# A change to a kernel

A Trainium2 kernel in raw Bass. Each change is traced through the code before it is run; then its result is given, and at the end why.

## The inputs

From the reference program:

~~~python
kernel_name = 'mk_perceiver_d1_seqx_r2_a2e981'
~~~

The reference program's inputs, by name, type and shape:

~~~text
x: float32 [2, 128, 2048]
ctx_4096: float32 [2, 2048, 2048]
L0_xattn_x1_scale: float32 [1]
L0_xattn_x1_zp: float32 [1]
L0_xattn_x2_scale: float32 [1]
L0_xattn_x2_zp: float32 [1]
L0_attn_attn_qkvw: float32 [2048, 6144]
L0_attn_attn_qkvb: float32 [6144]
L0_attn_attn_ow: float32 [2048, 2048]
L0_attn_attn_ob: float32 [2048]
L0_ffn_W_base: float32 [2048, 2048]
L0_ffn_b_base: float32 [2048]
L0_ffn_W_router: float32 [8, 2048]
L0_ffn_A: float32 [8, 16, 2048]
L0_ffn_B: float32 [8, 2048, 16]
~~~

## The kernel

This version passes the check below. Parts that the changes do not touch are left out, as marked.

~~~python
import concourse.bass as bass
from concourse import mybir
from contextlib import ExitStack
B, T, D = 2, 128, 2048
P = 128
HEADS, HD = 32, 64
EXPERTS, RANK = 8, 16
LORA_SCALING = 32.0 / RANK
EPS = 1e-5
KT = D // P
COLS = 512
CH = D // COLS
PIECES = 4
KP = KT // PIECES
PIECE = KP * COLS
GROUPS = 4
TILES = 4
AW = EXPERTS * RANK + EXPERTS
SCALE = HD ** -0.5
ROUND = 1.5 * 2.0 ** 23
QMAX, QMID = 255.0, 128.0
CTX_PIECES = B * CH * PIECES
OW0, BASE0, LORA = 12, 16, 17
WEIGHT_CHUNKS = 21
def perceiver_layer(nc, x_in, ctx_pieces, quant_in, qkv_pieces, qk_bias_in, v_bias_in, ow_pieces, ob_in,
                    base_pieces, base_bias_in, aw_pieces, expert_b_in, out):
    fp32, f32r, bf16, u32 = mybir.dt.float32, mybir.dt.float32r, mybir.dt.bfloat16, mybir.dt.uint32
    ALU = mybir.AluOpType
    ACT = mybir.ActivationFunctionType
    AX = mybir.AxisListType
    ctx = ExitStack()
    with ctx:
        def sb(name, shape, dt=fp32):
            return ctx.enter_context(nc.sbuf_tensor(name, shape, dt))
        def sem(name):
            return ctx.enter_context(nc.semaphore(name))
        x = sb("x", [P, B, D])
        xT_hi = sb("xT_hi", [P, KT, B * T], f32r)
        xT_lo = sb("xT_lo", [P, KT, B * T], f32r)
        attT_hi = sb("attT_hi", [P, KT, B * T], f32r)
        attT_lo = sb("attT_lo", [P, KT, B * T], f32r)
        raw = sb("raw", [P, PIECES, PIECE])
        w_hi = sb("w_hi", [P, PIECES, PIECE], f32r)
        w_lo = sb("w_lo", [P, PIECES, PIECE], f32r)
        group = sb("group", [P, 3, 1024])
        qT = group[:, 0, :].rearrange("p (t n) -> p t n", t=TILES)
        kT = group[:, 1, :].rearrange("p (t n) -> p t n", t=TILES)
        v = group[:, 2, :].rearrange("p (b n) -> p b n", b=B)
        xn = group[:, 0:2, :].rearrange("p a n -> p (a n)")
        xq = group[:, 2, :].bitcast(bf16)
        soft = sb("soft", [P, 4, COLS])
        probs = soft[:, 0:2, :]
        probsT = soft[:, 2:4, :]
        xqT = soft[:, :, :].rearrange("p a n -> p (a n)").bitcast(bf16).rearrange(
            "p (b k t) -> p b k t", b=B, k=KT)
        h_part = soft[:, 0, :]
        h = soft[:, 1, :]
        hwT = soft[:, 2, 0:B * T].rearrange("p (b t) -> p b t", b=B)
        rows = sb("rows", [P, 2, D])
        ctx_q = rows[:, :, :].rearrange("p a n -> p (a n)").bitcast(bf16).rearrange(
            "p (s n) -> p s n", s=PIECES)
        expert_b = rows[:, 1, :]
        col_term = sb("col_term", [P, COLS])
        ident = sb("ident", [P, P])
        ident_bf = sb("ident_bf", [P, P], bf16)
        ones_bf = sb("ones_bf", [P, P], bf16)
        qk_bias = sb("qk_bias", [P, 2 * KT])
        quant = sb("quant", [P, 4])
        inv_s1, inv_s2, off1, off2, s12, col_scale, off12 = (sb(n, [P, 1]) for n in (
            "inv_s1", "inv_s2", "off1", "off2", "s12", "col_scale", "off12"))
        row_term = sb("row_term", [P, B])
        row_sum = sb("row_sum", [P, B])
        stats = sb("stats", [P, B, CH, 6])
        mean_var = sb("mean_var", [P, B, 2])
        var_eps, root, inv_root, better, rstd, xq_scale, xq_bias = (sb(n, [P, B]) for n in (
            "var_eps", "root", "inv_root", "better", "rstd", "xq_scale", "xq_bias"))
        row_max, neg_max, exp_sum, inv_sum = (sb(n, [P, 4, TILES]) for n in (
            "row_max", "neg_max", "exp_sum", "inv_sum"))
        expert_ids = sb("expert_ids", [P, EXPERTS])
        top_prob, route_exp, route_prob, one_hot, combine = (sb(n, [P, B, EXPERTS]) for n in (
            "top_prob", "route_exp", "route_prob", "one_hot", "combine"))
        top_id = sb("top_id", [P, B, EXPERTS], u32)
        top_idf = sb("top_idf", [P, B, EXPERTS])
        route_max, route_sum, route_inv, top2_sum, top2_inv = (sb(n, [P, B]) for n in (
            "route_max", "route_sum", "route_inv", "top2_sum", "top2_inv"))
        top2_weight = sb("top2_weight", [P, B, 2])
        ps = ctx.enter_context(nc.psum_tensor("ps", [P, 8, COLS], fp32))
        SET_A, SET_B = 0, 2
        SCORES, PROBST, ATT = 4, 6, 7
        x_in_done = [sem(f"x_in_done{b}") for b in range(B)]
        quant_in_done = sem("quant_in_done")
        qk_bias_done = sem("qk_bias_done")
        ctx_in = [sem(f"ctx_in{j}") for j in range(PIECES)]
        weights_in = [sem(f"weights_in{j}") for j in range(PIECES)]
        row_in = [sem(f"row_in{i}") for i in range(2)]
        constants = sem("constants")
        ident_zero = sem("ident_zero")
        setup = sem("setup")
        quant_ready = sem("quant_ready")
        root_arg, root_done = sem("root_arg"), sem("root_done")
        xq_affine = sem("xq_affine")
        xq_scaled = sem("xq_scaled")
        xq_ready = sem("xq_ready")
        xq_summed = sem("xq_summed")
        xq_turned = sem("xq_turned")
        xqT_ready = sem("xqT_ready")
        ctx_scaled = sem("ctx_scaled")
        ctx_rounded = sem("ctx_rounded")
        ctx_quantised = sem("ctx_quantised")
        ctx_used = sem("ctx_used")
        col_ready = sem("col_ready")
        x1_sum = sem("x1_sum")
        x1_ready = sem("x1_ready")
        x1_stats = sem("x1_stats")
        normalised = sem("normalised")
        xn_turned = sem("xn_turned")
        xT_hi_ready = sem("xT_hi_ready")
        xT_ready = sem("xT_ready")
        w_hi_ready = sem("w_hi_ready")
        w_ready = sem("w_ready")
        w_used = sem("w_used")
        m0_done = sem("m0_done")
        qk_stored = sem("qk_stored")
        v_stored = sem("v_stored")
        scored = sem("scored")
        max_ready, neg_max_ready = sem("max_ready"), sem("neg_max_ready")
        exp_ready = sem("exp_ready")
        inv_sum_ready = sem("inv_sum_ready")
        probs_ready = sem("probs_ready")
        probs_turned = sem("probs_turned")
        probsT_ready = sem("probsT_ready")
        att_done = sem("att_done")
        att_hi_ready = sem("att_hi_ready")
        att_ready = sem("att_ready")
        bias_added = sem("bias_added")
        x2_ready = sem("x2_ready")
        x2_stats = sem("x2_stats")
        h_part_ready = sem("h_part_ready")
        h_ready = sem("h_ready")
        route_exps = sem("route_exps")
        route_arg = sem("route_arg")
        route = sem("route")
        hw_ready = sem("hw_ready")
        hw_turned = sem("hw_turned")
        hwT_ready = sem("hwT_ready")
        out_summed = sem("out_summed")
        out_ready = sem("out_ready")
        stored = sem("stored")
        block = ctx.enter_context(nc.Block())
        def columns(n):
            return bass.ds(n * COLS, COLS)
        @block.sync
        def _(sp):
            sp.dma_start(quant[:, :], quant_in.partition_broadcast(P)).then_inc(quant_in_done, 16)
            sp.dma_start(x[:, 0, :], x_in[0, :, :]).then_inc(x_in_done[0], 16)
            def ctx_piece(c, j, first=False):
                if not first:
                    sp.wait_ge(ctx_quantised, (c - 1) * PIECES + j + 1)
                sp.dma_start(raw[:, j, :], ctx_pieces[c, j, :, :]).then_inc(ctx_in[j], 16)
            for j in range(PIECES):
                ctx_piece(0, j, first=True)
            sp.dma_start(x[:, 1, :], x_in[1, :, :]).then_inc(x_in_done[1], 16)
            sp.dma_start(qk_bias[:, :], qk_bias_in).then_inc(qk_bias_done, 16)
            with sp.Fori(1, B * CH) as c:
                for j in range(PIECES):
                    ctx_piece(c, j)
            def weight_piece(source, c, w, j):
                sp.wait_ge(w_ready, (w - 1) * PIECES + j + 1)
                width = source.shape[-1]
                sp.dma_start(raw[:, j, 0:width], source[c, j, :, :]).then_inc(weights_in[j], 16)
            for j in range(PIECES):
                sp.wait_ge(ctx_quantised, CTX_PIECES - PIECES + j + 1)
                sp.dma_start(raw[:, j, :], qkv_pieces[0, j, :, :]).then_inc(weights_in[j], 16)
            with sp.Fori(1, OW0) as c:
                for j in range(PIECES):
                    weight_piece(qkv_pieces, c, c, j)
            with sp.Fori(0, CH) as c:
                for j in range(PIECES):
                    weight_piece(ow_pieces, c, c + OW0, j)
            for j in range(PIECES):
                weight_piece(base_pieces, 0, BASE0, j)
            for j in range(PIECES):
                weight_piece(aw_pieces, 0, LORA, j)
            with sp.Fori(1, CH) as c:
                for j in range(PIECES):
                    weight_piece(base_pieces, c, c + LORA, j)
            for c in range(CH):
                for b in range(B):
                    sp.wait_ge(out_ready, 2 * c + b + 1)
                    sp.dma_start(out[b, :, c * COLS:(c + 1) * COLS], x[:, b, c * COLS:(c + 1) * COLS])\
                      .then_inc(stored, 16)
            sp.wait_ge(stored, 16 * CH * B)
        @block.gpsimd
        def _(pool):
            pool.memset(ident_bf[:, :], 0.0).then_inc(ident_zero, 1)
            pool.memset(ident[:, :], 0.0).then_inc(ident_zero, 1)
            pool.memset(ones_bf[:, :], 1.0).then_inc(constants, 1)
            for e in range(EXPERTS):
                ins = pool.memset(expert_ids[:, e:e + 1], float(e))
            ins.then_inc(constants, 1)
            pool.wait_ge(ident_zero, 2)
            for m in (ident_bf, ident):
                pool.affine_select(out=m[:, :], in_=m[:, :], compare_op=ALU.not_equal, fill=1.0, base=0,
                                   pattern=[[-1, P]], channel_multiplier=1).then_inc(constants, 1)
            pool.wait_ge(ctx_used, CTX_PIECES)
            pool.dma_start(rows[:, 0, :], v_bias_in.partition_broadcast(P)).then_inc(row_in[0], 16)
            pool.dma_start(rows[:, 1, :], ob_in.partition_broadcast(P)).then_inc(row_in[1], 16)
            pool.wait_ge(row_in[1], 16)
            for b in range(B):
                pool.wait_ge(normalised, b + 1)
                pool.tensor_tensor(x[:, b, :], x[:, b, :], rows[:, 1, :], ALU.add).then_inc(bias_added, 1)
            pool.wait_ge(bias_added, B)
            pool.dma_start(expert_b, expert_b_in).then_inc(row_in[1], 16)
            pool.wait_ge(v_stored, GROUPS)
            pool.dma_start(rows[:, 0, :], base_bias_in.partition_broadcast(P)).then_inc(row_in[0], 16)
            pool.wait_ge(row_in[0], 32)
            for b in range(B):
                pool.wait_ge(normalised, B + b + 1)
                pool.tensor_tensor(x[:, b, :], x[:, b, :], rows[:, 0, :], ALU.add).then_inc(bias_added, 1)
        @block.scalar
        def _(act):
            def ln_root(k, b):
                act.wait_ge(root_arg, k)
                act.activation(root[:, b:b + 1], var_eps[:, b:b + 1], ACT.Sqrt).then_inc(root_done, 1)
            def xq_scale_shift(b):
                act.wait_ge(xq_affine, b + 1)
                if b:
                    act.wait_ge(xq_summed, b)
                act.activation(xn, x[:, b, :], ACT.Identity, scale=xq_scale[:, b:b + 1],
                               bias=xq_bias[:, b:b + 1]).then_inc(xq_scaled, 1)
            def xq_sums(b):
                act.wait_ge(xq_ready, b + 1)
                act.activation(xn, xq, ACT.Copy, accum_out=row_sum[:, b:b + 1]).then_inc(xq_summed, 1)
            def xq_copies(b):
                for i in range(2):
                    act.wait_ge(xq_turned, 2 * b + i + 1)
                    act.activation(xqT[:, b, 8 * i:8 * i + 8, :].rearrange("p k t -> p (k t)"),
                                   ps[:, 4 + 2 * b + i, :].bitcast(bf16), ACT.Copy).then_inc(xqT_ready, 1)
            def ctx_scale(c, j):
                act.wait_ge(ctx_in[j], 16 * (c + 1))
                act.activation(raw[:, j, :], raw[:, j, :], ACT.Identity, scale=inv_s2[:, 0:1],
                               bias=quant[:, 3:4]).then_inc(ctx_scaled, 1)
            def ctx_columns(b, n):
                c = b * CH + n
                act.wait_ge(ctx_used, PIECES * (c + 1))
                if not (b == 0 and isinstance(n, int) and n == 0):
                    act.wait_ge(x1_sum, c)
                act.activation(col_term[:, :], ps[:, bass.ds(2 * n + 1, 1), :].rearrange("p a n -> p (a n)"),
                               ACT.Identity, scale=col_scale[:, 0:1],
                               bias=row_term[:, b:b + 1]).then_inc(col_ready, 1)
            def xT_round(k, b):
                for i in range(4):
                    act.wait_ge(xn_turned, k + i + 1)
                    act.activation(xT_hi[:, 4 * i:4 * i + 4, b * T:(b + 1) * T],
                                   ps[:, 4 + i, :].rearrange("p (k t) -> p k t", k=4), ACT.Copy)\
                       .then_inc(xT_hi_ready, 1)
            def ctx_chunk(b, n):
                ctx_scale(b * CH + n, 0)
                ctx_scale(b * CH + n, 1)
                ctx_columns(b, n - 1)
                ctx_scale(b * CH + n, 2)
                ctx_scale(b * CH + n, 3)
            ln_root(1, 0)
            xq_scale_shift(0)
            ctx_scale(0, 0)
            xq_copies(0)
            for j in range(1, PIECES):
                ctx_scale(0, j)
            xq_sums(0)
            ln_root(2, 1)
            ctx_scale(1, 0)
            ctx_scale(1, 1)
            xq_scale_shift(1)
            act.wait_ge(quant_ready, 2)
            ctx_columns(0, 0)
            ctx_scale(1, 2)
            ctx_scale(1, 3)
            xq_sums(1)
            xq_copies(1)
            with act.Fori(2, CH) as n:
                ctx_chunk(0, n)
            act.wait_ge(quant_ready, 3)
            ctx_scale(CH, 0)
            ctx_scale(CH, 1)
            ctx_columns(0, CH - 1)
            ctx_scale(CH, 2)
            ctx_scale(CH, 3)
            ln_root(3, 0)
            ctx_chunk(1, 1)
            xT_round(0, 0)
            with act.Fori(2, CH) as n:
                ctx_chunk(1, n)
            def split(w, j, used=None, width=PIECE):
                act.wait_ge(weights_in[j], 16 * (w + 1))
                if used is not None:
                    act.wait_ge(w_used, used)
                if width == PIECE:
                    dst, src = w_hi[:, j, :], raw[:, j, :]
                else:
                    dst = w_hi[:, j, 0:2 * width].rearrange("p (k c) -> p k c", k=KP)[:, :, 0:AW]
                    src = raw[:, j, 0:width].rearrange("p (k c) -> p k c", k=KP)
                act.activation(dst, src, ACT.Copy).then_inc(w_hi_ready, 1)
            def split_next(w, j):
                split(w + 1, j, PIECES * w + j + 1)
            def store_qk(which, g, w, guard=None):
                act.wait_ge(w_used, PIECES * (w + 1))
                if guard is not None:
                    act.wait_ge(*guard)
                dst, first = (qT, SET_A) if which == 0 else (kT, SET_B)
                for t in range(TILES):
                    ins = act.activation(dst[:, t, :], ps[:, first + t // 2, 256 * (t % 2):256 * (t % 2) + 256],
                                         ACT.Identity, bias=qk_bias[:, bass.ds(which * KT + g * TILES + t, 1)])
                ins.then_inc(qk_stored, 1)
            def exps(g, q):
                act.wait_ge(neg_max_ready, 4 * g + q + 1)
                if q >= 2:
                    act.wait_ge(probs_turned, 4 * g + q - 1)
                for t in range(TILES):
                    ins = act.activation(probs[:, q % 2, t * T:(t + 1) * T],
                                         ps[:, SCORES + q % 2, t * T:(t + 1) * T], ACT.Exp, scale=SCALE,
                                         bias=neg_max[:, q, t:t + 1], accum_out=exp_sum[:, q, t:t + 1])
                ins.then_inc(exp_ready, 1)
            def copy_probsT(g, q):
                act.wait_ge(probs_turned, 4 * g + q + 1)
                if q >= 2:
                    act.wait_ge(att_done, 2 * g + 1)
                act.activation(probsT[:, q % 2, :], ps[:, PROBST, :], ACT.Copy).then_inc(probsT_ready, 1)
            def att_round(g, b):
                act.wait_ge(att_done, 2 * g + b + 1)
                act.activation(attT_hi[:, bass.ds(g * TILES, TILES), b * T:(b + 1) * T],
                               ps[:, ATT, :].rearrange("p (t n) -> p t n", t=TILES), ACT.Copy)\
                   .then_inc(att_hi_ready, 1)
            split(0, 0)
            ctx_columns(1, CH - 1)
            split(0, 1)
            ln_root(4, 1)
            split(0, 2)
            split(0, 3)
            xT_round(4, 1)
            act.wait_ge(qk_bias_done, 16)
            for j in range(PIECES):
                split_next(0, j)
            for j in range(PIECES - 1):
                split_next(1, j)
            store_qk(0, 0, 1, (xn_turned, 8))
            split_next(1, 3)
            for j in range(PIECES - 1):
                split_next(2, j)
            store_qk(1, 0, 2)
            split_next(2, 3)
            def attention_1(g, w):
                exps(g, 0)
                exps(g, 1)
                split_next(w, 0)
                copy_probsT(g, 0)
                exps(g, 2)
                split_next(w, 1)
                copy_probsT(g, 1)
                exps(g, 3)
                split_next(w, 2)
                att_round(g, 0)
                copy_probsT(g, 2)
            with act.Fori(1, GROUPS) as g:
                wq = 3 * g
                attention_1(g - 1, wq)
                store_qk(0, g, wq, (scored, 4 * g))
                split_next(wq, 3)
                copy_probsT(g - 1, 3)
                split_next(wq + 1, 0)
                att_round(g - 1, 1)
                split_next(wq + 1, 1)
                split_next(wq + 1, 2)
                store_qk(1, g, wq + 1)
                split_next(wq + 1, 3)
                for j in range(PIECES):
                    split_next(wq + 2, j)
            attention_1(GROUPS - 1, OW0)
            copy_probsT(GROUPS - 1, 3)
            att_round(GROUPS - 1, 1)
            split(OW0 + 1, 3, PIECES * OW0 + 6)
            for w in (OW0 + 1, OW0 + 2):
                for j in range(PIECES):
                    split_next(w, j)
            ln_root(5, 0)
# ... lines 385 to 408 left out
        def _(dve):
            steps = [0]
            def step(ins):
                steps[0] += 1
                ins.then_inc(setup, 1)
                dve.wait_ge(setup, steps[0])
            def ln_start(k, b):
                step(dve.bn_aggr(mean_var[:, b, :], stats[:, b, :, :].rearrange("p c s -> p (c s)")))
                dve.tensor_scalar(var_eps[:, b:b + 1], mean_var[:, b, 1:2], EPS, None, ALU.add)\
                   .then_inc(root_arg, 1)
            def ln_finish(k, b):
                dve.wait_ge(root_done, k)
                s = slice(b, b + 1)
                step(dve.reciprocal(inv_root[:, s], root[:, s]))
                step(dve.tensor_scalar(better[:, s], var_eps[:, s], inv_root[:, s], root[:, s], ALU.mult, ALU.add))
                step(dve.tensor_scalar(better[:, s], better[:, s], 0.5, None, ALU.mult))
                step(dve.reciprocal(rstd[:, s], better[:, s]))
            def normalise(b):
                dve.tensor_scalar(xn, x[:, b, :], mean_var[:, b, 0:1], rstd[:, b:b + 1], ALU.subtract, ALU.mult)\
                   .then_inc(normalised, 1)
            def quant_terms():
                dve.wait_ge(quant_in_done, 16)
                dve.reciprocal(inv_s1[:, :], quant[:, 0:1])
                dve.tensor_scalar(off1[:, :], quant[:, 1:2], -1.0, QMID, ALU.mult, ALU.add)
                dve.tensor_scalar(off2[:, :], quant[:, 3:4], -1.0, QMID, ALU.mult, ALU.add)
                step(dve.tensor_tensor(s12[:, :], quant[:, 0:1], quant[:, 2:3], ALU.mult))
                step(dve.tensor_tensor(off12[:, :], s12[:, :], off2[:, :], ALU.mult))
                dve.tensor_tensor(col_scale[:, :], s12[:, :], off1[:, :], ALU.mult)
                dve.reciprocal(inv_s2[:, :], quant[:, 2:3]).then_inc(quant_ready, 1)
            def to_integers(dst, a):
                return dve.tensor_scalar(dst, a, ROUND, ROUND + QMID, ALU.add, ALU.subtract)
            def cut(a):
                return dve.tensor_scalar(a, a, -QMID, QMAX - QMID, ALU.max, ALU.min)
            def ln1_start(b):
                dve.wait_ge(x_in_done[b], 16)
                for n in range(CH):
                    ins = dve.bn_stats(stats[:, b, n, :], x[:, b, n * COLS:(n + 1) * COLS])
                step(ins)
                ln_start(b + 1, b)
            def ln1_affine(b):
                ln_finish(b + 1, b)
                s = slice(b, b + 1)
                step(dve.tensor_scalar(xq_scale[:, s], rstd[:, s], inv_s1[:, 0:1], None, ALU.mult))
                step(dve.tensor_scalar(xq_bias[:, s], xq_scale[:, s], mean_var[:, b, 0:1], -1.0, ALU.mult, ALU.mult))
                dve.tensor_scalar(xq_bias[:, s], xq_bias[:, s], quant[:, 1:2], None, ALU.add).then_inc(xq_affine, 1)
            def ln1_quantise(b):
                dve.wait_ge(xq_scaled, b + 1)
                if b:
                    dve.wait_ge(xq_turned, 2)
                step(to_integers(xq, xn))
                cut(xq).then_inc(xq_ready, 1)
            quant_terms()
            ln1_start(0)
            ln1_affine(0)
            ln1_quantise(0)
            def ctx_round(c, j, first):
                dve.wait_ge(ctx_scaled, PIECES * c + j + 1)
                if not first:
                    dve.wait_ge(ctx_used, PIECES * (c - 1) + j + 1)
                to_integers(ctx_q[:, j, :], raw[:, j, :]).then_inc(ctx_rounded, 1)
            def ctx_cut(c, j):
                dve.wait_ge(ctx_rounded, PIECES * c + j + 1)
                cut(ctx_q[:, j, :]).then_inc(ctx_quantised, 1)
            def ctx_pair(c, j, first=False):
                ctx_round(c, j, first)
                ctx_round(c, j + 1, first)
                ctx_cut(c, j)
                ctx_cut(c, j + 1)
            def x1_update(b, n):
                c = b * CH + n
                dve.wait_ge(col_ready, c + 1)
                dve.scalar_tensor_tensor(out=col_term[:, :],
                                         in0=ps[:, bass.ds(2 * n, 1), :].rearrange("p a n -> p (a n)"),
                                         scalar=s12[:, 0:1], in1=col_term[:, :], op0=ALU.mult, op1=ALU.add)\
                   .then_inc(x1_sum, 1)
                dve.wait_ge(x1_sum, c + 1)
                dve.tensor_tensor(x[:, b, columns(n)], x[:, b, columns(n)], col_term[:, :], ALU.add)\
                   .then_inc(x1_ready, 1)
                dve.wait_ge(x1_ready, c + 1)
                dve.bn_stats(stats[:, b, bass.ds(n, 1), :].rearrange("p a s -> p (a s)"), x[:, b, columns(n)])\
                   .then_inc(x1_stats, 1)
            def row_terms(b):
                dve.wait_ge(xq_summed, b + 1)
                step(dve.tensor_scalar(row_term[:, b:b + 1], off1[:, :], float(D), row_sum[:, b:b + 1],
                                       ALU.mult, ALU.add))
                dve.tensor_scalar(row_term[:, b:b + 1], row_term[:, b:b + 1], off12[:, 0:1], None,
                                  ALU.mult).then_inc(quant_ready, 1)
            def ctx_chunk(b, n):
                ctx_pair(b * CH + n, 0)
                x1_update(b, n - 1)
                ctx_pair(b * CH + n, 2)
            ctx_pair(0, 0, first=True)
            ctx_pair(0, 2, first=True)
            row_terms(0)
            ln1_start(1)
            ctx_pair(1, 0)
            ln1_affine(1)
            x1_update(0, 0)
            ctx_pair(1, 2)
            ln1_quantise(1)
            row_terms(1)
            with dve.Fori(2, CH) as n:
                ctx_chunk(0, n)
            ctx_pair(CH, 0)
            x1_update(0, CH - 1)
            dve.wait_ge(x1_stats, CH)
            ln_start(3, 0)
            ctx_pair(CH, 2)
            ln_finish(3, 0)
            dve.wait_ge(xq_turned, 2 * B)
            normalise(0)
            def xT_rest(k, b):
                for i in range(4):
                    dve.wait_ge(xT_hi_ready, k + i + 1)
                    part = xT_hi[:, 4 * i:4 * i + 4, b * T:(b + 1) * T].bitcast(fp32)
                    dve.tensor_tensor(xT_lo[:, 4 * i:4 * i + 4, b * T:(b + 1) * T],
                                      ps[:, 4 + i, :].rearrange("p (k t) -> p k t", k=4), part,
                                      ALU.subtract).then_inc(xT_ready, 1)
            ctx_chunk(1, 1)
            xT_rest(0, 0)
            with dve.Fori(2, CH) as n:
                ctx_chunk(1, n)
            def split(w, j, width=PIECE):
                dve.wait_ge(w_hi_ready, PIECES * w + j + 1)
                if width == PIECE:
                    dst, src, hi = w_lo[:, j, :], raw[:, j, :], w_hi[:, j, :].bitcast(fp32)
                else:
                    both = w_hi[:, j, 0:2 * width].rearrange("p (k c) -> p k c", k=KP)
                    dst, hi = both[:, :, AW:2 * AW], both[:, :, 0:AW].bitcast(fp32)
                    src = raw[:, j, 0:width].rearrange("p (k c) -> p k c", k=KP)
                dve.tensor_tensor(dst, src, hi, ALU.subtract).then_inc(w_ready, 1)
            split(0, 0)
            x1_update(1, CH - 1)
            dve.wait_ge(x1_stats, 2 * CH)
            ln_start(4, 1)
            split(0, 1)
            ln_finish(4, 1)
            dve.wait_ge(xn_turned, 4)
            normalise(1)
            split(0, 2)
            split(0, 3)
            xT_rest(4, 1)
            def store_v(g, w, bank):
                dve.wait_ge(w_used, PIECES * (w + 1))
                for b in range(B):
                    ins = dve.tensor_tensor(v[:, b, :], ps[:, bank + b, :], rows[:, 0, columns(g)], ALU.add)
                ins.then_inc(v_stored, 1)
            dve.wait_ge(row_in[0], 16)
            for j in range(PIECES - 1):
                split(1, j)
            store_v(0, 0, SET_B)
            split(1, 3)
            for j in range(PIECES):
                split(2, j)
            for j in range(PIECES):
                split(3, j)
            def maxima(g, q):
                dve.wait_ge(scored, 4 * g + q + 1)
                dve.tensor_reduce(row_max[:, q, :], ps[:, SCORES + q % 2, :].rearrange("p (t n) -> p t n", t=TILES),
                                  AX.X, ALU.max).then_inc(max_ready, 1)
                dve.wait_ge(max_ready, 4 * g + q + 1)
                dve.tensor_scalar(neg_max[:, q, :], row_max[:, q, :], -SCALE, None, ALU.mult)\
                   .then_inc(neg_max_ready, 1)
            def divide_by_sums(g, q):
                dve.wait_ge(exp_ready, 4 * g + q + 1)
                dve.reciprocal(inv_sum[:, q, :], exp_sum[:, q, :]).then_inc(inv_sum_ready, 1)
                dve.wait_ge(inv_sum_ready, 4 * g + q + 1)
                for t in range(TILES):
                    part = probs[:, q % 2, t * T:(t + 1) * T]
                    ins = dve.tensor_scalar(part, part, inv_sum[:, q, t:t + 1], None, ALU.mult)
                ins.then_inc(probs_ready, 1)
            def att_rest(g, b):
                dve.wait_ge(att_hi_ready, 2 * g + b + 1)
                dve.tensor_tensor(attT_lo[:, bass.ds(g * TILES, TILES), b * T:(b + 1) * T],
                                  ps[:, ATT, :].rearrange("p (t n) -> p t n", t=TILES),
                                  attT_hi[:, bass.ds(g * TILES, TILES), b * T:(b + 1) * T].bitcast(fp32),
                                  ALU.subtract).then_inc(att_ready, 1)
            def attention_1(g, w):
# ... lines 587 to 597 left out
                att_rest(g, 0)
            with dve.Fori(1, GROUPS) as g:
                wq = 3 * g
                attention_1(g - 1, wq)
# ... lines 602 to 611 left out
            def x2_update(w, c, b, bank, used=None):
                dve.wait_ge(w_used, PIECES * (w + 1) if used is None else used)
                xc = x[:, b, c * COLS:(c + 1) * COLS]
                dve.tensor_tensor(xc, xc, ps[:, bank, :], ALU.add).then_inc(x2_ready, 1)
                updates[0] += 1
                dve.wait_ge(x2_ready, updates[0])
                dve.bn_stats(stats[:, b, c, :], xc).then_inc(x2_stats, 1)
# ... lines 619 to 666 left out
            for b in range(B):
# ... lines 668 to 683 left out
                for e in range(EXPERTS):
                    part = h[:, b * AW + e * RANK:b * AW + (e + 1) * RANK]
                    ins = dve.tensor_scalar(part, part, combine[:, b, e:e + 1], None, ALU.mult)
                ins.then_inc(hw_ready, 1)
            for j in range(PIECES - 1):
# ... lines 689 to 692 left out
            def out_update(c, bank):
                dve.wait_ge(out_summed, c + 1)
                for b in range(B):
                    xc = x[:, b, c * COLS:(c + 1) * COLS]
                    dve.tensor_tensor(xc, xc, ps[:, bank + b, :], ALU.add).then_inc(out_ready, 1)
# ... lines 698 to 705 left out
        def _(pe):
            def ctx_chunk(b, n):
                c = b * CH + n
                for j in range(PIECES):
                    pe.wait_ge(ctx_quantised, PIECES * c + j + 1)
                    for k in range(KP):
                        kt = j * KP + k
                        moving = ctx_q[:, j, k * COLS:(k + 1) * COLS]
                        for lhsT, bank in ((xqT[:, b, kt, :], 2 * n), (ones_bf[:, :], 2 * n + 1)):
                            ins = pe.matmul(ps[:, bass.ds(bank, 1), :].rearrange("p a n -> p (a n)"), lhsT, moving,
                                            start=kt == 0, stop=kt == KT - 1)
                    ins.then_inc(ctx_used, 1)
            def turn_xn(k, b):
                pe.wait_ge(normalised, k // 4 + 1)
                for i in range(4):
                    if k:
                        pe.wait_ge(xT_ready, k - 4 + i + 1)
                    for t in range(4):
                        kt = 4 * i + t
                        ins = pe.transpose(ps[:, 4 + i, t * P:(t + 1) * P], xn[:, kt * P:(kt + 1) * P], ident[:, :])
                    ins.then_inc(xn_turned, 1)
            def turn_xq(b):
                pe.wait_ge(xq_ready, b + 1)
                for i in range(2):
                    for t in range(8):
                        kt = 8 * i + t
                        ins = pe.transpose(ps[:, 4 + 2 * b + i, :].bitcast(bf16)[:, t * P:(t + 1) * P],
                                           xq[:, kt * P:(kt + 1) * P], ident_bf[:, :])
                    ins.then_inc(xq_turned, 1)
            pe.wait_ge(constants, 4)
            turn_xq(0)
            pe.wait_ge(xqT_ready, 2)
            with pe.Fori(0, 2) as n:
                ctx_chunk(0, n)
            turn_xq(1)
            pe.wait_ge(xqT_ready, 4)
            with pe.Fori(2, CH) as n:
                ctx_chunk(0, n)
            pe.wait_ge(x1_ready, 1)
# ... lines 745 to 749 left out
            pe.wait_ge(xT_ready, 4)
            with pe.Fori(2, CH) as n:
                ctx_chunk(1, n)
            def tokens_piece(lhs_hi, lhs_lo, j, first_bank, batches, closes=True):
                for b in batches:
                    tok = slice(b * T, (b + 1) * T)
                    for k in range(KP):
                        kt = j * KP + k
                        cols = slice(k * COLS, (k + 1) * COLS)
                        for n, (a, w) in enumerate(((lhs_hi, w_hi), (lhs_hi, w_lo), (lhs_lo, w_hi))):
                            ins = pe.matmul(ps[:, first_bank + b, :], a[:, kt, tok], w[:, j, cols],
                                            start=kt == 0 and n == 0,
                                            stop=closes and kt == KT - 1 and n == 2)
                return ins
            def piece_ready(w, j):
                pe.wait_ge(w_ready, PIECES * w + j + 1)
            def tokens_chunk(lhs_hi, lhs_lo, w, bank):
                for j in range(PIECES):
                    piece_ready(w, j)
                    tokens_piece(lhs_hi, lhs_lo, j, bank, range(B)).then_inc(w_used, 1)
            def features_piece(w, j, bank):
                piece_ready(w, j)
                for k in range(KP):
                    kt = j * KP + k
                    for t in range(TILES):
                        cols = slice(k * COLS + t * P, k * COLS + (t + 1) * P)
                        for n, (wp, a) in enumerate(((w_hi, xT_hi), (w_lo, xT_hi), (w_hi, xT_lo))):
                            ins = pe.matmul(ps[:, bank + t // 2, 256 * (t % 2):256 * (t % 2) + 256],
                                            wp[:, j, cols], a[:, kt, :], start=kt == 0 and n == 0 and t % 2 == 0,
                                            stop=kt == KT - 1 and n == 2, skip_group_check=True)
                ins.then_inc(w_used, 1)
            pe.wait_ge(x1_ready, CH + 2)
# ... lines 782 to 794 left out
            def scores(g, q):
                if q >= 2:
                    pe.wait_ge(exp_ready, 4 * g + q - 1)
                r, tok = slice(HD * (q % 2), HD * (q % 2) + HD), slice((q // 2) * T, (q // 2 + 1) * T)
                for t in range(TILES):
                    ins = pe.matmul(ps[:, SCORES + q % 2, t * T:(t + 1) * T], qT[r, t, tok], kT[r, t, tok],
                                    start=True, stop=True)
                ins.then_inc(scored, 1)
            def turn_probs(g, q):
                pe.wait_ge(probs_ready, 4 * g + q + 1)
                if q:
                    pe.wait_ge(probsT_ready, 4 * g + q)
                for t in range(TILES):
                    ins = pe.transpose(ps[:, PROBST, t * T:(t + 1) * T], probs[:, q % 2, t * T:(t + 1) * T],
                                       ident[:, :])
                ins.then_inc(probs_turned, 1)
            def attend(g, b):
                pe.wait_ge(probsT_ready, 4 * g + 2 * b + 2)
                pe.wait_ge(v_stored, g + 1)
                if b:
                    pe.wait_ge(att_ready, 2 * g + b)
                for t in range(TILES):
                    for odd in range(2):
                        head = 2 * t + odd
                        ins = pe.matmul(ps[HD * odd:HD * (odd + 1), ATT, t * T:(t + 1) * T],
                                        v[:, b, head * HD:(head + 1) * HD], probsT[:, odd, t * T:(t + 1) * T],
                                        start=True, stop=True)
                ins.then_inc(att_done, 1)
            with pe.Fori(1, GROUPS) as g:
                wq = 3 * g
                last = g - 1
# ... lines 826 to 846 left out
            def ow_piece(w, j, bank, batches=range(B)):
                piece_ready(w, j)
                return tokens_piece(attT_hi, attT_lo, j, bank, batches)
            last = GROUPS - 1
            pe.wait_ge(qk_stored, 2 * GROUPS)
# ... lines 852 to 885 left out
            for j in range(PIECES):
                piece_ready(BASE0, j)
                tokens_piece(xT_hi, xT_lo, j, SET_B, (0,), closes=False)
                if j == 2:
                    turn_xn(12, 1)
            pe.wait_ge(xT_ready, 16)
            for j in range(PIECES):
                tokens_piece(xT_hi, xT_lo, j, SET_B, (1,), closes=False).then_inc(w_used, 1)
            for j in range(PIECES):
                piece_ready(LORA, j)
# ... lines 896 to 903 left out
            def base_chunk(c, bank):
                for j in range(PIECES):
                    piece_ready(LORA + c, j)
                    tokens_piece(xT_hi, xT_lo, j, bank, range(B), closes=False).then_inc(w_used, 1)
            def add_lora(c, bank):
                for b in range(B):
                    ins = pe.matmul(ps[:, bank + b, :], hwT[:, b, :], expert_b[:, c * COLS:(c + 1) * COLS],
                                    start=False, stop=True)
                ins.then_inc(out_summed, 1)
            pe.wait_ge(x2_ready, 8)
# ... lines 914 to 928 left out
def _in_pieces(w, chunks):
    n = w.shape[1] // chunks
    return w.reshape(PIECES, KP, P, chunks, n).transpose(3, 0, 2, 1, 4).reshape(chunks, PIECES, P, KP * n)
def kernel(x, ctx_4096, L0_xattn_x1_scale, L0_xattn_x1_zp, L0_xattn_x2_scale, L0_xattn_x2_zp, L0_attn_attn_qkvw,
           L0_attn_attn_qkvb, L0_attn_attn_ow, L0_attn_attn_ob, L0_ffn_W_base, L0_ffn_b_base, L0_ffn_W_router,
           L0_ffn_A, L0_ffn_B):
    import numpy as np
    import concourse.bacc as bacc
    from concourse.bass_utils import run_bass_kernel_spmd
    x, ctx_4096, qkvw, qkvb, ow, ob, w_base, b_base, w_router, a, b = (np.asarray(t) for t in (
# ... lines 939 to 942 left out
    arrays = {
        "x_in": x,
        "ctx_pieces": np.concatenate([_in_pieces(c, CH) for c in ctx_4096]),
        "quant_in": np.concatenate([np.asarray(t).reshape(1) for t in (
            L0_xattn_x1_scale, L0_xattn_x1_zp, L0_xattn_x2_scale, L0_xattn_x2_zp)]),
# ... lines 948 to 957 left out
    arrays = {name: np.ascontiguousarray(t) for name, t in arrays.items()}
    nc = bacc.Bacc("TRN2", target_bir_lowering=False, num_devices=1, dynamic_dma_scratch_size=4096)
    args = [nc.dram_tensor(n, t.shape, mybir.dt.from_np(t.dtype), kind="ExternalInput").ap()
            for n, t in arrays.items()]
    out = nc.dram_tensor("out", (B, T, D), mybir.dt.float32, kind="ExternalOutput").ap()
    perceiver_layer(nc, *args, out)
    r = run_bass_kernel_spmd(nc, [arrays], core_ids=[0])
    return r.results[0]["out"]
~~~

## The check

Each version is built for the chip and then run in the instruction-level simulator with its race detector on. The run must end, and the outputs must be finite and agree with the reference within bounds. A version can fail by a data race, a semaphore race, a deadlock, NaN or inf, wrong values, a read of memory that it has not written, or a refusal by the build. The simulator fills memory that was never written with NaN and refuses most reads of bytes that still belong to an earlier tile. The race detector takes semaphore waits and drains, with what follows from them, as order. Queue order serves between TensorE's matmuls and transposes, except in the row-tile case below; on another engine it does not order a compute instruction's write after an earlier compute instruction's read, whatever the distance. It also counts as data races, when nothing orders them, two engines on one PSUM bank and 32-partition quadrant, reads included; two matmuls from different row tiles of one tiling mode into one bank and quadrant; and two Pool instructions in which different Q7 cores both read or both write the same 16 partitions, the cores being counted from each operand's start partition. A wait on an engine's compute instruction covers its earlier compute instructions. Most reads of SBUF or PSUM bytes last written under another tensor's name are refused, padding included.

## Change 1, to the kernel above

~~~diff
--- before.py
+++ after.py
@@ -20,6 +20,7 @@
 ROUND = 1.5 * 2.0 ** 23
 QMAX, QMID = 255.0, 128.0
 CTX_PIECES = B * CH * PIECES
+CTX_SLOTS = 2 * PIECES
 OW0, BASE0, LORA = 12, 16, 17
 WEIGHT_CHUNKS = 21
 def perceiver_layer(nc, x_in, ctx_pieces, quant_in, qkv_pieces, qk_bias_in, v_bias_in, ow_pieces, ob_in,
@@ -40,6 +41,8 @@
         attT_hi = sb("attT_hi", [P, KT, B * T], f32r)
         attT_lo = sb("attT_lo", [P, KT, B * T], f32r)
         raw = sb("raw", [P, PIECES, PIECE])
+        with nc.sbuf_tensor("ctx_raw", [P, CTX_SLOTS, PIECE], fp32) as ctx_raw:
+            pass
         w_hi = sb("w_hi", [P, PIECES, PIECE], f32r)
         w_lo = sb("w_lo", [P, PIECES, PIECE], f32r)
         group = sb("group", [P, 3, 1024])
@@ -90,7 +93,7 @@
         x_in_done = [sem(f"x_in_done{b}") for b in range(B)]
         quant_in_done = sem("quant_in_done")
         qk_bias_done = sem("qk_bias_done")
-        ctx_in = [sem(f"ctx_in{j}") for j in range(PIECES)]
+        ctx_in = [sem(f"ctx_in{s}") for s in range(CTX_SLOTS)]
         weights_in = [sem(f"weights_in{j}") for j in range(PIECES)]
         row_in = [sem(f"row_in{i}") for i in range(2)]
         constants = sem("constants")
@@ -147,29 +150,31 @@
         out_ready = sem("out_ready")
         stored = sem("stored")
         block = ctx.enter_context(nc.Block())
+        def ctx_slot(c, j):
+            return c % 2 * PIECES + j
         def columns(n):
             return bass.ds(n * COLS, COLS)
         @block.sync
         def _(sp):
             sp.dma_start(quant[:, :], quant_in.partition_broadcast(P)).then_inc(quant_in_done, 16)
             sp.dma_start(x[:, 0, :], x_in[0, :, :]).then_inc(x_in_done[0], 16)
-            def ctx_piece(c, j, first=False):
-                if not first:
-                    sp.wait_ge(ctx_quantised, (c - 1) * PIECES + j + 1)
-                sp.dma_start(raw[:, j, :], ctx_pieces[c, j, :, :]).then_inc(ctx_in[j], 16)
-            for j in range(PIECES):
-                ctx_piece(0, j, first=True)
+            def ctx_piece(c, slot):
+                sp.dma_start(ctx_raw[:, slot, :], ctx_pieces[c, slot % PIECES, :, :]).then_inc(ctx_in[slot], 16)
+            for slot in range(PIECES):
+                ctx_piece(0, slot)
             sp.dma_start(x[:, 1, :], x_in[1, :, :]).then_inc(x_in_done[1], 16)
+            for slot in range(PIECES, CTX_SLOTS):
+                ctx_piece(1, slot)
             sp.dma_start(qk_bias[:, :], qk_bias_in).then_inc(qk_bias_done, 16)
-            with sp.Fori(1, B * CH) as c:
-                for j in range(PIECES):
-                    ctx_piece(c, j)
+            with sp.Fori(1, B * CH // 2) as pair:
+                for slot in range(CTX_SLOTS):
+                    sp.wait_ge(ctx_rounded, (pair - 1) * CTX_SLOTS + slot + 1)
+                    ctx_piece(2 * pair + slot // PIECES, slot)
             def weight_piece(source, c, w, j):
                 sp.wait_ge(w_ready, (w - 1) * PIECES + j + 1)
                 width = source.shape[-1]
                 sp.dma_start(raw[:, j, 0:width], source[c, j, :, :]).then_inc(weights_in[j], 16)
             for j in range(PIECES):
-                sp.wait_ge(ctx_quantised, CTX_PIECES - PIECES + j + 1)
                 sp.dma_start(raw[:, j, :], qkv_pieces[0, j, :, :]).then_inc(weights_in[j], 16)
             with sp.Fori(1, OW0) as c:
                 for j in range(PIECES):
@@ -237,8 +242,9 @@
                     act.activation(xqT[:, b, 8 * i:8 * i + 8, :].rearrange("p k t -> p (k t)"),
                                    ps[:, 4 + 2 * b + i, :].bitcast(bf16), ACT.Copy).then_inc(xqT_ready, 1)
             def ctx_scale(c, j):
-                act.wait_ge(ctx_in[j], 16 * (c + 1))
-                act.activation(raw[:, j, :], raw[:, j, :], ACT.Identity, scale=inv_s2[:, 0:1],
+                part = ctx_raw[:, ctx_slot(c, j), :]
+                act.wait_ge(ctx_in[ctx_slot(c, j)], 16 * (c // 2 + 1))
+                act.activation(part, part, ACT.Identity, scale=inv_s2[:, 0:1],
                                bias=quant[:, 3:4]).then_inc(ctx_scaled, 1)
             def ctx_columns(b, n):
                 c = b * CH + n
@@ -277,7 +283,7 @@
             ctx_scale(1, 3)
             xq_sums(1)
             xq_copies(1)
-            with act.Fori(2, CH) as n:
+            for n in range(2, CH):
                 ctx_chunk(0, n)
             act.wait_ge(quant_ready, 3)
             ctx_scale(CH, 0)
@@ -288,7 +294,7 @@
             ln_root(3, 0)
             ctx_chunk(1, 1)
             xT_round(0, 0)
-            with act.Fori(2, CH) as n:
+            for n in range(2, CH):
                 ctx_chunk(1, n)
             def split(w, j, used=None, width=PIECE):
                 act.wait_ge(weights_in[j], 16 * (w + 1))
@@ -330,6 +336,7 @@
                 act.activation(attT_hi[:, bass.ds(g * TILES, TILES), b * T:(b + 1) * T],
                                ps[:, ATT, :].rearrange("p (t n) -> p t n", t=TILES), ACT.Copy)\
                    .then_inc(att_hi_ready, 1)
+            act.wait_ge(ctx_rounded, CTX_PIECES - PIECES)
             split(0, 0)
             ctx_columns(1, CH - 1)
             split(0, 1)
@@ -465,7 +472,7 @@
                 dve.wait_ge(ctx_scaled, PIECES * c + j + 1)
                 if not first:
                     dve.wait_ge(ctx_used, PIECES * (c - 1) + j + 1)
-                to_integers(ctx_q[:, j, :], raw[:, j, :]).then_inc(ctx_rounded, 1)
+                to_integers(ctx_q[:, j, :], ctx_raw[:, ctx_slot(c, j), :]).then_inc(ctx_rounded, 1)
             def ctx_cut(c, j):
                 dve.wait_ge(ctx_rounded, PIECES * c + j + 1)
                 cut(ctx_q[:, j, :]).then_inc(ctx_quantised, 1)
@@ -507,7 +514,7 @@
             ctx_pair(1, 2)
             ln1_quantise(1)
             row_terms(1)
-            with dve.Fori(2, CH) as n:
+            for n in range(2, CH):
                 ctx_chunk(0, n)
             ctx_pair(CH, 0)
             x1_update(0, CH - 1)
@@ -526,7 +533,7 @@
                                       ALU.subtract).then_inc(xT_ready, 1)
             ctx_chunk(1, 1)
             xT_rest(0, 0)
-            with dve.Fori(2, CH) as n:
+            for n in range(2, CH):
                 ctx_chunk(1, n)
             def split(w, j, width=PIECE):
                 dve.wait_ge(w_hi_ready, PIECES * w + j + 1)
~~~

### Trace

1. Hunks in order.
 - The constant `CTX_SLOTS` = 8 is added.
 - `ctx_raw` [128, 8, 2048] fp32 is allocated and released at once, before `w_hi` and `w_lo`.
 - `ctx_in` grows from 4 to 8 semaphores.
 - `ctx_slot` is added. The SP context loads go to `ctx_raw` in pairs of chunks and wait on `ctx_rounded`. The first weight loads into `raw` lose their `ctx_quantised` wait.
 - `ctx_scale` works in `ctx_raw`.
 - Two ACT `Fori` loops become Python loops.
 - ACT waits for `ctx_rounded` 28 before `split(0, 0)`.
 - `ctx_round` reads `ctx_raw`.
 - Two DVE `Fori` loops become Python loops.

2. Placement. KP = 16/4 = 4 and PIECE = 4·512 = 2048, so one slot is 8192 bytes per partition. `ctx_raw` takes 8·8192 = 65536 bytes. `w_hi` and `w_lo` each take 4·8192 = 32768 bytes, together 65536. The context manager frees `ctx_raw` on exit, so the two next allocations fill the freed range exactly: slots 0–3 lie under `w_hi[:, 0..3]` and slots 4–7 under `w_lo[:, 0..3]`. `group`, written early as `xn`, starts where `w_lo` ends and so lies outside `ctx_raw`. The tensor list's final total does not grow.

3. Are reads under a stale name possible? `ctx_raw` bytes are written by SP DMA and by ACT under the name `ctx_raw`, then read by ACT and DVE under that name. `w_hi` is first written by ACT `split(0, j)` and read afterwards by DVE and PE; `w_lo` is first written by DVE `split(0, j)` and read by PE after `piece_ready`. The names hold provided that the first weight write to a slot follows the last context read, which steps 6 and 7 test.

4. SP loads. Chunk 0 fills slots 0–3 and chunk 1 fills slots 4–7, with no wait on fresh bytes. The loop has pair = 1, 2, 3.
 - First trip, slot 0: wait `ctx_rounded` ≥ 1, load chunk 2 piece 0. The earlier user is chunk 0 piece 0, whose round is increment number 1.
 - First trip, slot 7: wait ≥ 8, load chunk 3 piece 3; the earlier user is chunk 1 piece 3, increment 8.
 - Middle trip, pair 2, slot 5: wait ≥ 14, load chunk 5 piece 1; the earlier user is chunk 3 piece 1, increment 4·3+1+1 = 14.
 - Last trip, pair 3, slot 7: wait ≥ 24, load chunk 7 piece 3; the earlier user is chunk 5 piece 3, increment 24.
 
 Rounds are issued on DVE in piece order (`ctx_round(c, j)`, then `j + 1`), so the counts name the right pieces. Each round waited for `ctx_scaled`, so the in-place ACT access is finished too. Dropping `ctx_quantised` here is sound because the cut touches only `ctx_q`.

5. `ctx_in` values. Slot s receives chunks c with c % 2 = s // 4. ACT waits 16·(c//2+1): 16 for chunks 0 and 1, 32 for 2 and 3, 48 for 4 and 5, 64 for 6 and 7. Could two loads of one slot fill one count together? The second is issued only after the round of the first, which follows ACT's wait on the full count. The Trainium skill's DMA page advises one semaphore per in-flight slot, because partial increments of two transfers can mix; that is the arrangement here.

6. Does ACT's `split(0, j)` overwrite a context slot in use? It writes `w_hi[:, j]`, which is slot j, last used by chunk 6. The new line is `act.wait_ge(ctx_rounded, CTX_PIECES - PIECES)`, 32 − 4 = 28. Chunk 6's pieces have round increments 25–28. All four are finished, and through them the ACT scales and the loads. Chunk 7 may still be in slots 4–7, which this engine does not write as weights. The one wait precedes all four splits.

7. Does DVE's `split(0, j)` overwrite slot 4+j while its own rounds still read it? Queue order would not serve. However `ctx_cut(7, j)` holds `dve.wait_ge(ctx_rounded, PIECES * c + j + 1)`, up to 28+3+1 = 32, and it stands before `split(0, 0)`. DVE has therefore waited for all 32 rounds, and chunk 7's scales and loads precede those.

8. `raw` is now used by weights alone. The first four loads go to untouched bytes, so the removed `ctx_quantised` wait guarded nothing that remains. Later loads still wait `w_ready`, (w−1)·4+j+1, counted from DVE's read of `raw`, and ACT's read precedes it through `w_hi_ready`.

9. Did another ACT or DVE access lean on the old chain from `ctx_in` to `ctx_quantised`? The candidate is `col_term`: ACT waits only `x1_sum` c, while DVE's add reads `col_term` after that. For chunk c, ACT also waits `ctx_used` 4(c+1), which needs `ctx_quantised` 4c+4. DVE issues those cuts after `x1_update` of c−1, which waited `x1_ready` c. That holds for c = 1 (`x1_update(0, 0)` before `ctx_pair(1, 2)`), c = 4 (before `ctx_pair(CH, 2)`) and c = 7. `xn` is ordered by `xq_ready`, `xq_summed` and `xq_scaled`, and `xqT` by `xq_turned` and `xqT_ready`; no load takes part. PE lines 745 to 749 are left out, but the DVE issue order they meet is unchanged.

10. Unrolled loops. `ctx_slot` uses `c % 2`, and c is now a Python int at every ACT and DVE call. For n = 2, 3, `ctx_columns(0, 1)` and `ctx_columns(0, 2)` do not meet the n = 0 exemption, so they wait `x1_sum` 1 and 2. `bass.ds` with ints already serves `ctx_columns(0, 0)`. On SP, `2 * pair + slot // PIECES` and the wait value are affine in the loop value, the form of `3 * g` and of the earlier waits.

11. Deadlock. Before its wait for 28, ACT has issued all 32 scales and the columns up to `ctx_columns(1, 2)`. DVE needs `col_ready` for (1, 1) inside chunk 6 and for (1, 2) inside chunk 7; both are issued. PE supplies `ctx_used` from quantised pieces without any weight. SP reaches chunk 7's loads on rounds up to 24, which need only earlier loads. No cycle appears. `x1_update(1, 3)` comes after DVE's `split(0, 0)`, and ACT issues `split(0, 0)` before `ctx_columns(1, 3)`, so that order matches.

12. Legality. `ctx_raw` is fp32 SBUF with step-one 2048-element runs, valid for SP DMA, ACT in place, and DVE input. Four more semaphores are added to fewer than a hundred, against the 256 on the core, of which some are reserved.

13. Weighing. The riskiest access is the first weight write over a released buffer. ACT's side is closed by the wait for `ctx_rounded` 28 and DVE's by `ctx_cut`'s wait for 32. A small doubt remains over using a handle after its context has closed; the printed lines show no refusal. The forecast is a pass.

Verdict before the run: it passes the check (chance of passing: 88 in 100).

### Result

The version passed the check.

## Why change 1 passed

A near version failed with a semaphore race:

~~~text
SemaphoreRace: Activation (I-351) waits for semaphore $104 ctx_in0 >= 16, which can be met by SP (I-54) (incremented it to 16) and also by SP (I-59) (incremented it to 32): on hardware the wait may pass after either.
~~~

From that version to this one (the hunks that bear on the fault; 5 others are left out):

~~~diff
--- before.py
+++ after.py
@@ -94,5 +94,5 @@
         quant_in_done = sem("quant_in_done")
         qk_bias_done = sem("qk_bias_done")
-        ctx_in = [sem(f"ctx_in{j}") for j in range(PIECES)]
+        ctx_in = [sem(f"ctx_in{s}") for s in range(CTX_SLOTS)]
         weights_in = [sem(f"weights_in{j}") for j in range(PIECES)]
         row_in = [sem(f"row_in{i}") for i in range(2)]
@@ -152,7 +152,5 @@
         block = ctx.enter_context(nc.Block())
         def ctx_slot(c, j):
-            if isinstance(c, int):
-                return ctx_raw[:, c % 2 * PIECES + j, :]
-            return ctx_raw[:, bass.ds(c % 2 * PIECES + j, 1), :].rearrange("p a n -> p (a n)")
+            return c % 2 * PIECES + j
         def columns(n):
             return bass.ds(n * COLS, COLS)
@@ -161,17 +159,16 @@
             sp.dma_start(quant[:, :], quant_in.partition_broadcast(P)).then_inc(quant_in_done, 16)
             sp.dma_start(x[:, 0, :], x_in[0, :, :]).then_inc(x_in_done[0], 16)
-            def ctx_piece(c, j):
-                if not isinstance(c, int):
-                    sp.wait_ge(ctx_rounded, (c - 2) * PIECES + j + 1)
-                sp.dma_start(ctx_slot(c, j), ctx_pieces[c, j, :, :]).then_inc(ctx_in[j], 16)
-            for j in range(PIECES):
-                ctx_piece(0, j)
+            def ctx_piece(c, slot):
+                sp.dma_start(ctx_raw[:, slot, :], ctx_pieces[c, slot % PIECES, :, :]).then_inc(ctx_in[slot], 16)
+            for slot in range(PIECES):
+                ctx_piece(0, slot)
             sp.dma_start(x[:, 1, :], x_in[1, :, :]).then_inc(x_in_done[1], 16)
-            for j in range(PIECES):
-                ctx_piece(1, j)
+            for slot in range(PIECES, CTX_SLOTS):
+                ctx_piece(1, slot)
             sp.dma_start(qk_bias[:, :], qk_bias_in).then_inc(qk_bias_done, 16)
-            with sp.Fori(2, B * CH) as c:
-                for j in range(PIECES):
-                    ctx_piece(c, j)
+            with sp.Fori(1, B * CH // 2) as pair:
+                for slot in range(CTX_SLOTS):
+                    sp.wait_ge(ctx_rounded, (pair - 1) * CTX_SLOTS + slot + 1)
+                    ctx_piece(2 * pair + slot // PIECES, slot)
             def weight_piece(source, c, w, j):
                 sp.wait_ge(w_ready, (w - 1) * PIECES + j + 1)
@@ -246,6 +243,7 @@
                                    ps[:, 4 + 2 * b + i, :].bitcast(bf16), ACT.Copy).then_inc(xqT_ready, 1)
             def ctx_scale(c, j):
-                act.wait_ge(ctx_in[j], 16 * (c + 1))
-                act.activation(ctx_slot(c, j), ctx_slot(c, j), ACT.Identity, scale=inv_s2[:, 0:1],
+                part = ctx_raw[:, ctx_slot(c, j), :]
+                act.wait_ge(ctx_in[ctx_slot(c, j)], 16 * (c // 2 + 1))
+                act.activation(part, part, ACT.Identity, scale=inv_s2[:, 0:1],
                                bias=quant[:, 3:4]).then_inc(ctx_scaled, 1)
             def ctx_columns(b, n):
~~~

The easiest place to break is chunk 1's load, issued with no wait while chunk 0's load of the same piece may be in flight. The protection is `.then_inc(ctx_in[slot], 16)` with eight semaphores, met by `act.wait_ge(ctx_in[ctx_slot(c, j)], 16 * (c // 2 + 1))`. Slot 0 counts chunks 0, 2, 4 and 6. Chunk 2's load follows `ctx_rounded` ≥ 1, and that round follows ACT's scale, which waited for 16, so only chunk 0 can meet the wait for 16.

In the near version both loads used `.then_inc(ctx_in[j], 16)`, and `ctx_piece` skipped its wait for integer c, chunks 0 and 1. The message names exactly that: `ctx_in0 >= 16` can be met by I-54 or I-59. These are likely the loads of piece 0 of chunks 0 and 1.

The rule is in the message, and the Trainium skill's DMA page agrees: partial completions of two transfers in flight can fill one count, so each slot in flight that is waited for on its own needs its own semaphore.

The reused bytes hold too: ACT waits for `ctx_rounded` 28 before writing `w_hi`, and DVE's last `ctx_cut` waits for 32 before `w_lo`.

On a chip. No chip run of this version is shown, and a pass in the simulator leaves that open.

The trace in hindsight. The forecast was right. Step 5 decided it: per-slot semaphores and waits of 16, 32, 48 and 64, with a slot's next load issued only after the previous one was consumed. Steps 6 and 7 close the other large risk, the weights over released context bytes; 28 and 32 recount correctly. Step 4's 1, 8, 14 and 24 also hold. Step 9 noted PE lines left out and relied on the printed DVE order. The pass settles step 13's doubt about using `ctx_raw` after its context closed, as far as the build and simulator go.

To carry over. When a change lets a second load start before the first one is consumed, check that no two loads in flight increment the same semaphore unless every wait on it counts both, and recount each wait per slot. If the new buffer shares bytes with a later one, check that each engine's first write there waits for the last read.
